# Phase A: per-group layer-norm statistics pipelined with the tanh/transpose/projection loop, value evacuation moved to the scalar engine, input-load semaphores cut to two

A Trainium2 kernel in raw Bass, reviewed for correctness before it was run.

## The reference

~~~python
import numpy as np
import jax
import jax.numpy as jnp
def _softmax(x, axis=-1):
    return jax.nn.softmax(x, axis=axis)
def _gelu(x):
    return jax.nn.gelu(x, approximate=True)
def _silu(x):
    return jax.nn.silu(x)
def _sigmoid(x):
    return jax.nn.sigmoid(x)
def _layernorm(x, axis=-1, eps=1e-05):
    m = jnp.mean(x, axis=axis, keepdims=True)
    v = jnp.var(x, axis=axis, keepdims=True)
    return (x - m) / jnp.sqrt(v + eps)
def _scatter_add(tgt, idx, src, axis=0):
    return tgt.at[idx].add(src)
def _segment_sum(src, seg, n):
    return jax.ops.segment_sum(src, seg, n)
kernel_name = 'mk_seq_preln_d2_jaxref_r4_398adb'
def setup_inputs(seed: int=0):
    np.random.seed(seed)
    _w = jnp.asarray
    def _L0_attn_setup():
        import jax, jax.numpy as jnp
        import numpy as np
        B, L, D, H = (4, 1024, 256, 16)
        LN_EPS = 1e-05
        def _gated_delta_rule(q, k, v, lam, beta, d):
            def step(S, inp):
                k_t, v_t, q_t = inp
                S = lam * S
                u = beta * (v_t - jnp.einsum('kv,k->v', S, k_t))
                S = S + k_t[:, None] * u[None, :]
                o = jnp.einsum('kv,k->v', S, q_t)
                return (S, o)
            def scan_one(k_h, v_h, q_h):
                S0 = jnp.zeros((d, d), dtype=q.dtype)
                _, o = jax.lax.scan(step, S0, (k_h, v_h, q_h))
                return o
            return jax.vmap(scan_one)(k, v, q)
        key = jax.random.key(seed)
        k0, k1 = jax.random.split(key, 2)
        x = jax.random.normal(k0, (B, L, D), dtype=jnp.float32)
        W = jax.random.normal(k1, (D, D), dtype=jnp.float32) / jnp.sqrt(D).astype(jnp.float32)
        ln_gamma = jnp.ones((D,), dtype=jnp.float32)
        ln_beta = jnp.zeros((D,), dtype=jnp.float32)
        eta = jnp.asarray(0.01, dtype=jnp.float32)
        lam_logit = jnp.asarray(np.log(0.99) - np.log(0.01), dtype=jnp.float32)
        return {'x': x, 'W': W, 'ln_gamma': ln_gamma, 'ln_beta': ln_beta, 'eta': eta, 'lam_logit': lam_logit}
    _L0_attn_in = _L0_attn_setup()
    def _L0_ffn_setup():
        import jax, jax.numpy as jnp
        import numpy as np
        H = 256
        I = 128
        E = 8
        TOPK = 2
        NGROUP = 4
        TOPKG = 2
        SCALE = 1.0
        B, S = (4, 256)
        def _gate(xf, gate_weight, bias):
            T = xf.shape[0]
            logits = xf @ gate_weight.T
            scores = jax.nn.sigmoid(logits)
            scores_for_choice = scores + bias[None, :]
            gsz = E // NGROUP
            grp = scores_for_choice.reshape(T, NGROUP, gsz)
            group_scores = jax.lax.top_k(grp, 2)[0].sum(-1)
            _, group_idx = jax.lax.top_k(group_scores, TOPKG)
            rows = jnp.arange(T)[:, None]
            group_mask = jnp.zeros((T, NGROUP), xf.dtype).at[rows, group_idx].set(1.0)
            score_mask = jnp.broadcast_to(group_mask[:, :, None], (T, NGROUP, gsz)).reshape(T, E)
            tmp_scores = jnp.where(score_mask > 0, scores_for_choice, 0.0)
            _, topk_idx = jax.lax.top_k(tmp_scores, TOPK)
            topk_weight = jnp.take_along_axis(scores, topk_idx, axis=1)
            if TOPK > 1:
                topk_weight = topk_weight / (topk_weight.sum(-1, keepdims=True) + 1e-20)
            topk_weight = topk_weight * SCALE
            return (topk_idx, topk_weight)
        key = jax.random.key(seed)
        k0, k1, k2, k3, k4 = jax.random.split(key, 5)
        return {'hidden_states': jax.random.normal(k0, (B, S, H), jnp.float32), 'gate_weight': jax.random.normal(k1, (E, H), jnp.float32) * (1.0 / np.sqrt(H)), 'e_score_correction_bias': jnp.zeros((E,), jnp.float32), 'gate_proj': jax.random.normal(k2, (E, I, H), jnp.float32) * 0.02, 'up_proj': jax.random.normal(k3, (E, I, H), jnp.float32) * 0.02, 'down_proj': jax.random.normal(k4, (E, H, I), jnp.float32) * 0.02}
    _L0_ffn_in = _L0_ffn_setup()
    def _L1_attn_setup():
        import jax, jax.numpy as jnp
        import numpy as np
        B, T, E, H = (2, 512, 256, 16)
        D = E // H
        key = jax.random.key(seed)
        k = jax.random.split(key, 6)
        return {'x': jax.random.normal(k[0], (B, T, E), dtype=jnp.float32), 'w_att_val': jax.random.normal(k[1], (H, D, D), dtype=jnp.float32) * (6.0 / D) ** 0.5, 'wv_w': jax.random.normal(k[2], (E, E), dtype=jnp.float32) * E ** (-0.5), 'wv_b': jnp.zeros((E,), dtype=jnp.float32), 'out_w': jax.random.normal(k[3], (E, E), dtype=jnp.float32) * E ** (-0.5), 'out_b': jnp.zeros((E,), dtype=jnp.float32)}
    _L1_attn_in = _L1_attn_setup()
    def _L1_ffn_setup():
        import jax, jax.numpy as jnp
        import numpy as np
        DIM = 256
        HIDDEN = 768
        SCALE = 1.0 / 127.0
        def _dequant(w_int, dtype):
            return w_int.astype(dtype) * jnp.asarray(SCALE, dtype)
        key = jax.random.key(seed)
        k_x, k_g, k_u, k_d = jax.random.split(key, 4)
        x = jax.random.normal(k_x, (4, 512, DIM), dtype=jnp.float32)
        w_gate = jax.random.randint(k_g, (HIDDEN, DIM), -127, 128, dtype=jnp.int32)
        w_up = jax.random.randint(k_u, (HIDDEN, DIM), -127, 128, dtype=jnp.int32)
        w_down = jax.random.randint(k_d, (DIM, HIDDEN), -127, 128, dtype=jnp.int32)
        return {'x': x, 'w_gate': w_gate, 'w_up': w_up, 'w_down': w_down}
    _L1_ffn_in = _L1_ffn_setup()
    _d = {'L0_attn_x': _L0_attn_in['x'], 'L0_attn_W': _L0_attn_in['W'], 'L0_attn_ln_gamma': _L0_attn_in['ln_gamma'], 'L0_attn_ln_beta': _L0_attn_in['ln_beta'], 'L0_attn_eta': _L0_attn_in['eta'], 'L0_attn_lam_logit': _L0_attn_in['lam_logit'], 'L0_ffn_gate_weight': _L0_ffn_in['gate_weight'], 'L0_ffn_e_score_correction_bias': _L0_ffn_in['e_score_correction_bias'], 'L0_ffn_gate_proj': _L0_ffn_in['gate_proj'], 'L0_ffn_up_proj': _L0_ffn_in['up_proj'], 'L0_ffn_down_proj': _L0_ffn_in['down_proj'], 'L1_attn_w_att_val': _L1_attn_in['w_att_val'], 'L1_attn_wv_w': _L1_attn_in['wv_w'], 'L1_attn_wv_b': _L1_attn_in['wv_b'], 'L1_attn_out_w': _L1_attn_in['out_w'], 'L1_attn_out_b': _L1_attn_in['out_b'], 'L1_ffn_w_gate': _L1_ffn_in['w_gate'], 'L1_ffn_w_up': _L1_ffn_in['w_up'], 'L1_ffn_w_down': _L1_ffn_in['w_down']}
    _x0 = _d['L0_attn_x']
    _d['L0_attn_x'] = jax.random.normal(jax.random.fold_in(jax.random.key(seed), 1), (2, 2048, 256), dtype=_x0.dtype)
    del _x0
    return _d
def reference(L0_attn_x, L0_attn_W, L0_attn_ln_gamma, L0_attn_ln_beta, L0_attn_eta, L0_attn_lam_logit, L0_ffn_gate_weight, L0_ffn_e_score_correction_bias, L0_ffn_gate_proj, L0_ffn_up_proj, L0_ffn_down_proj, L1_attn_w_att_val, L1_attn_wv_w, L1_attn_wv_b, L1_attn_out_w, L1_attn_out_b, L1_ffn_w_gate, L1_ffn_w_up, L1_ffn_w_down):
    def _L0_attn_ref(x, W, ln_gamma, ln_beta, eta, lam_logit):
        import jax, jax.numpy as jnp
        import numpy as np
        B, L, D, H = (4, 1024, 256, 16)
        LN_EPS = 1e-05
        def _gated_delta_rule(q, k, v, lam, beta, d):
            def step(S, inp):
                k_t, v_t, q_t = inp
                S = lam * S
                u = beta * (v_t - jnp.einsum('kv,k->v', S, k_t))
                S = S + k_t[:, None] * u[None, :]
                o = jnp.einsum('kv,k->v', S, q_t)
                return (S, o)
            def scan_one(k_h, v_h, q_h):
                S0 = jnp.zeros((d, d), dtype=q.dtype)
                _, o = jax.lax.scan(step, S0, (k_h, v_h, q_h))
                return o
            return jax.vmap(scan_one)(k, v, q)
        Bx, Lx, Dx = x.shape
        d = Dx // H
        lam = jax.nn.sigmoid(lam_logit)
        beta = eta * (1.0 - lam) / d
        x_act = jnp.tanh(x)
        static_out = jnp.einsum('bld,ed->ble', x_act, W)
        def to_heads(t):
            return t.reshape(Bx, Lx, H, d).transpose(0, 2, 1, 3).reshape(Bx * H, Lx, d)
        q = to_heads(x_act)
        k = q
        v = to_heads(static_out)
        o = _gated_delta_rule(q, k, v, lam, beta, d)
        o_dyn = o.reshape(Bx, H, Lx, d).transpose(0, 2, 1, 3).reshape(Bx, Lx, Dx)
        y = static_out + o_dyn
        mu = jnp.mean(y, axis=-1, keepdims=True)
        var = jnp.mean(jnp.square(y - mu), axis=-1, keepdims=True)
        return (y - mu) * jax.lax.rsqrt(var + LN_EPS) * ln_gamma + ln_beta
    def _L0_ffn_ref(hidden_states, gate_weight, e_score_correction_bias, gate_proj, up_proj, down_proj):
        import jax, jax.numpy as jnp
        import numpy as np
        H = 256
        I = 128
        E = 8
        TOPK = 2
        NGROUP = 4
        TOPKG = 2
        SCALE = 1.0
        B, S = (4, 256)
        def _gate(xf, gate_weight, bias):
            T = xf.shape[0]
            logits = xf @ gate_weight.T
            scores = jax.nn.sigmoid(logits)
            scores_for_choice = scores + bias[None, :]
            gsz = E // NGROUP
            grp = scores_for_choice.reshape(T, NGROUP, gsz)
            group_scores = jax.lax.top_k(grp, 2)[0].sum(-1)
            _, group_idx = jax.lax.top_k(group_scores, TOPKG)
            rows = jnp.arange(T)[:, None]
            group_mask = jnp.zeros((T, NGROUP), xf.dtype).at[rows, group_idx].set(1.0)
            score_mask = jnp.broadcast_to(group_mask[:, :, None], (T, NGROUP, gsz)).reshape(T, E)
            tmp_scores = jnp.where(score_mask > 0, scores_for_choice, 0.0)
            _, topk_idx = jax.lax.top_k(tmp_scores, TOPK)
            topk_weight = jnp.take_along_axis(scores, topk_idx, axis=1)
            if TOPK > 1:
                topk_weight = topk_weight / (topk_weight.sum(-1, keepdims=True) + 1e-20)
            topk_weight = topk_weight * SCALE
            return (topk_idx, topk_weight)
        Bv, Sv, Hv = hidden_states.shape
        xf = hidden_states.reshape(-1, Hv).astype(jnp.float32)
        topk_idx, topk_weight = _gate(xf, gate_weight.astype(jnp.float32), e_score_correction_bias.astype(jnp.float32))
        y = jnp.zeros_like(xf)
        for e in range(E):
            combine_w = jnp.where(topk_idx == e, topk_weight, 0.0).sum(-1)
            g = xf @ gate_proj[e].T
            u = xf @ up_proj[e].T
            o = jax.nn.silu(g) * u @ down_proj[e].T
            y = y + combine_w[:, None] * o
        return y.reshape(Bv, Sv, Hv)
    def _L1_attn_ref(x, w_att_val, wv_w, wv_b, out_w, out_b):
        import jax, jax.numpy as jnp
        import numpy as np
        B, T, E, H = (2, 512, 256, 16)
        D = E // H
        b, t, e = x.shape
        h, d, _ = w_att_val.shape
        x_h = x.reshape(b, t, h, d).transpose(0, 2, 1, 3)
        xw = jnp.einsum('bhtd,hde->bhte', x_h, w_att_val)
        att = jnp.einsum('bhte,bhse->bhts', xw, x_h) / jnp.sqrt(jnp.asarray(d, x.dtype))
        att = jax.nn.softmax(att, axis=-1)
        vx = x @ wv_w.T + wv_b
        vx = vx.reshape(b, t, h, d).transpose(0, 2, 1, 3)
        o = jnp.einsum('bhts,bhsd->bhtd', att, vx)
        o = o.transpose(0, 2, 1, 3).reshape(b, t, e)
        return o @ out_w.T + out_b
    def _L1_ffn_ref(x, w_gate, w_up, w_down):
        import jax, jax.numpy as jnp
        import numpy as np
        DIM = 256
        HIDDEN = 768
        SCALE = 1.0 / 127.0
        def _dequant(w_int, dtype):
            return w_int.astype(dtype) * jnp.asarray(SCALE, dtype)
        wg = _dequant(w_gate, x.dtype)
        wu = _dequant(w_up, x.dtype)
        wd = _dequant(w_down, x.dtype)
        gate = jnp.einsum('bsd,hd->bsh', x, wg)
        up = jnp.einsum('bsd,hd->bsh', x, wu)
        h = jax.nn.silu(gate) * up
        return jnp.einsum('bsh,dh->bsd', h, wd)
    x = L0_attn_x
    x = x + _L0_attn_ref(_layernorm(x, axis=-1), L0_attn_W, L0_attn_ln_gamma, L0_attn_ln_beta, L0_attn_eta, L0_attn_lam_logit)
    x = x + _L0_ffn_ref(_layernorm(x, axis=-1), L0_ffn_gate_weight, L0_ffn_e_score_correction_bias, L0_ffn_gate_proj, L0_ffn_up_proj, L0_ffn_down_proj)
    x = x + _L1_attn_ref(_layernorm(x, axis=-1), L1_attn_w_att_val, L1_attn_wv_w, L1_attn_wv_b, L1_attn_out_w, L1_attn_out_b)
    x = x + _L1_ffn_ref(_layernorm(x, axis=-1), L1_ffn_w_gate, L1_ffn_w_up, L1_ffn_w_down)
    return x
_drawn_inputs = setup_inputs
def setup_inputs(seed=0):
    import zlib
    import numpy as np
    out = dict(_drawn_inputs(seed))
    spreads = {'L0_attn_ln_gamma': (1.0, 0.2),
     'L0_attn_ln_beta': (0.0, 0.1),
     'L0_ffn_e_score_correction_bias': (0.0, 0.8),
     'L1_attn_wv_b': (0.0, 0.1),
     'L1_attn_out_b': (0.0, 0.1)}
    factors = {'L0_ffn_gate_weight': 7.122,
     'L0_ffn_gate_proj': 6.071,
     'L0_ffn_up_proj': 5.973,
     'L0_ffn_down_proj': 6.006}
    for name, (base, spread) in spreads.items():
        noise = np.random.default_rng([zlib.crc32(name.encode()), seed]).standard_normal(out[name].shape)
        drawn = base * np.exp(spread * noise) if base else spread * noise
        out[name] = jnp.asarray(drawn.astype(out[name].dtype))
    for name, factor in factors.items():
        out[name] = (out[name] * factor).astype(out[name].dtype)
    return out
~~~

## The kernel before

This version passed the check below.

Parts that the change does not touch are left out, as marked.

~~~python
import numpy as np
import concourse.bass as bass
from concourse import mybir
from contextlib import ExitStack
P = 128
ALU = mybir.AluOpType
ACT = mybir.ActivationFunctionType
AX = mybir.AxisListType
F32 = mybir.dt.float32
BF16 = mybir.dt.bfloat16
I32 = mybir.dt.int32
F32R = mybir.dt.float32r
B, L, D, H = 2, 2048, 256, 16
d = D // H
BL = B * L
NT = BL // P
TPB = L // P
KC = D // P
GT = 4
NG = NT // GT
GTOK = GT * P
EPS = 1e-5
C = 8
VG = 4
VW = d // VG
NQ = L // (P // (B * H))
QB = NQ // C
SEG = 256
NSEG = L // SEG
QT = SEG // 4
QBLK = QT // C
SR = SEG // 4
NE, I_E = 8, 128
NGRP = 4
HID = 768
HC = HID // P
FSCALE = 1.0 / 127.0
MAGIC = float(0x5F3759DF)
class Chain:
    def __init__(self, eng, sem):
        self.eng, self.sem, self.n = eng, sem, 0
    def link(self, ins):
        self.n += 1
        ins.then_inc(self.sem, 1)
        self.eng.wait_ge(self.sem, self.n)
    def clear(self):
        self.eng.sem_clear(self.sem)
        self.n = 0
def rstd(dve, ch, mv, ve, ti, tj, t, rs, nm):
    ch.link(dve.tensor_scalar(ve, mv[:, :, 1], EPS, None, ALU.add))
    ch.link(dve.tensor_scalar(ti, ve.bitcast(I32), 1, None, ALU.arith_shift_right))
    ch.link(dve.tensor_scalar(tj, ti, -1.0, MAGIC, ALU.mult, ALU.add))
    r = tj.bitcast(F32)
    for step in range(3):
        ch.link(dve.tensor_tensor(t, r, r, ALU.mult))
        ch.link(dve.scalar_tensor_tensor(t, t, -0.5, ve, ALU.mult, ALU.mult))
        ch.link(dve.scalar_tensor_tensor(rs, t, 1.5, r, ALU.add, ALU.mult))
        r = rs
    return dve.scalar_tensor_tensor(nm, mv[:, :, 0], -1.0, rs, ALU.mult, ALU.mult)
def phase_a(nc, T, x_in, wT_in, kh, vh):
    X, ident = T["X"], T["ident"]
    with ExitStack() as c:
        sb = lambda n, s, dt=F32: c.enter_context(nc.sbuf_tensor("a_" + n, s, dt))
        sem = lambda n: c.enter_context(nc.semaphore("a_" + n))
        wT = sb("wT", [P, KC, D])
        st = sb("st", [P, NT, 6]); mv = sb("mv", [P, NT, 2])
        ve = sb("ve", [P, NT]); ti = sb("ti", [P, NT], I32); tj = sb("tj", [P, NT], I32); tt = sb("tt", [P, NT])
        rs = sb("rs", [P, NT]); nm = sb("nm", [P, NT])
        xa = sb("xa", [P, 2, GT, D]); xaT = sb("xaT", [P, 2, KC, GTOK]); vs = sb("vs", [P, 2, GT, D])
        psT = c.enter_context(nc.psum_tensor("a_psT", [P, 2, KC, GTOK], F32))
        psV = c.enter_context(nc.psum_tensor("a_psV", [P, 2, GT, D], F32))
        x_loaded = [sem(f"x_loaded{g}") for g in range(NG)]
        w_loaded = sem("w_loaded")
        chain = sem("chain"); stats = sem("stats")
        tanh_done = sem("tanh_done"); turned = sem("turned"); turned_kept = sem("turned_kept")
        v_done = sem("v_done"); v_kept = sem("v_kept")
        k_stored = [sem(f"k_stored{i}") for i in range(2)]
        v_stored = [sem(f"v_stored{i}") for i in range(2)]
        block = c.enter_context(nc.Block())
        @block.sync
        def _(sp):
            xt = x_in.rearrange("(n p) c -> p n c", p=P)
            sp.dma_start(X[:, 0:GT], xt[:, 0:GT]).then_inc(x_loaded[0], 16)
            sp.dma_start(wT[:], wT_in.rearrange("(k p) n -> p k n", p=P)).then_inc(w_loaded, 16)
            sp.dma_start(ident[:], T["ident_in"]).then_inc(w_loaded, 16)
            for g in range(1, NG):
                sp.dma_start(X[:, GT * g:GT * (g + 1)], xt[:, GT * g:GT * (g + 1)]).then_inc(x_loaded[g], 16)
            with sp.Fori(0, NG // 2) as i:
                for par in range(2):
                    g = 2 * i + par
                    sp.wait_ge(tanh_done, g * GT + GT)
                    for j in range(GT):
                        t0 = g * GTOK + j * P
                        sp.dma_start(kh[:, bass.ds(t0, P), :].rearrange("h t e -> t h e"),
                                     xa[:, par, j].rearrange("p (h e) -> p h e", h=H)).then_inc(k_stored[par], 16)
                    sp.wait_ge(v_kept, g + 1)
                    for j in range(GT):
                        t0 = g * GTOK + j * P
                        sp.dma_start(vh[:, bass.ds(t0, P), :].rearrange("h t e -> t h e"),
                                     vs[:, par, j].rearrange("p (h e) -> p h e", h=H)).then_inc(v_stored[par], 16)
            for par in range(2):
                sp.wait_ge(k_stored[par], NG // 2 * GT * 16 + GT * 16)
                sp.wait_ge(v_stored[par], NG // 2 * GT * 16 + GT * 16)
        @block.vector
        def _(dve):
            for par in range(2):
                dve.sem_inc(v_stored[par], GT * 16)
            ch = Chain(dve, chain)
            for g in range(NG):
                dve.wait_ge(x_loaded[g], 16)
                for n in range(GT * g, GT * g + GT):
                    last = nc.vector.bn_stats(st[:, n], X[:, n])
                ch.link(last)
                for n in range(GT * g, GT * g + GT):
                    last = nc.vector.bn_aggr(mv[:, n], st[:, n])
            ch.link(last)
            rstd(nc.vector, ch, mv[:], ve[:], ti[:], tj[:], tt[:], rs[:], nm[:]).then_inc(stats, 1)
            with dve.Fori(0, NG // 2) as i:
                for par in range(2):
                    g = 2 * i + par
                    dve.wait_ge(turned, g + 1)
                    nc.vector.tensor_copy(xaT[:, par], psT[:, par]).then_inc(turned_kept, 1)
                    dve.wait_ge(v_done, g + 1)
                    dve.wait_ge(v_stored[par], i * (GT * 16) + GT * 16)
                    nc.vector.tensor_copy(vs[:, par], psV[:, par]).then_inc(v_kept, 1)
        @block.scalar
        def _(act):
            for par in range(2):
                act.sem_inc(k_stored[par], GT * 16)
            act.wait_ge(stats, 1)
            with act.Fori(0, NG // 2) as i:
                for par in range(2):
                    g = 2 * i + par
                    act.wait_ge(k_stored[par], i * (GT * 16) + GT * 16)
                    act.wait_ge(turned_kept, g + 1)
                    for j in range(GT):
                        n = g * GT + j
                        nc.scalar.activation(xa[:, par, j], X[:, bass.ds(n, 1), :].rearrange("p a c -> p (a c)"), ACT.Tanh,
                                             bias=nm[:, bass.ds(n, 1)], scale=rs[:, bass.ds(n, 1)]).then_inc(tanh_done, 1)
        @block.tensor
        def _(pe):
            pe.sem_inc(turned_kept, 2)
            pe.wait_ge(w_loaded, 32)
            with pe.Fori(0, NG // 2) as i:
                for par in range(2):
                    g = 2 * i + par
                    pe.wait_ge(tanh_done, g * GT + GT)
                    pe.wait_ge(turned_kept, g + 1)
                    for k in range(KC):
                        for j in range(GT):
                            last = nc.tensor.transpose(psT[:, par, k, j * P:(j + 1) * P],
                                                       xa[:, par, j, k * P:(k + 1) * P], ident[:])
                    last.then_inc(turned, 1)
                    pe.wait_ge(turned_kept, g + 3)
                    for j in range(GT):
                        for k in range(KC):
                            last = nc.tensor.matmul(psV[:, par, j], xaT[:, par, k, j * P:(j + 1) * P], wT[:, k],
                                                    start=(k == 0), stop=(k == KC - 1))
                    last.then_inc(v_done, 1)
def head_quarters(ap, b):
    return ap[:, b * L:(b + 1) * L].rearrange("h (q t) e -> h q (t e)", q=L // NQ)
def phase_b(nc, T, eta_in, logit_in, kh, vh, kd, kt, tm, vg, w1):
    lam_c = T["lam_c"]
    with ExitStack() as c:
        sb = lambda n, s, dt=F32: c.enter_context(nc.sbuf_tensor("b_" + n, s, dt))
        sem = lambda n: c.enter_context(nc.semaphore("b_" + n))
        HB = QB // 2
        HQ = NQ // 2
        SQ = NQ // 8
        OWN = (2, 4)
        rows = [i for i in range(1, C) if i not in OWN]
        Kq = sb("Kq", [P, NQ, d]); Vq = sb("Vq", [P, NQ, d]); S1 = sb("S1", [P, NQ * d])
        prod = sb("prod", [P, 2, HB * (C - 1) * d]); own = sb("own", [P, HB * max(OWN) * d])
        sq = sb("sq", [P, 2, SQ, d])
        N = sb("N", [P, QB, C, C]); Tm = sb("Tm", [P, QB, C, C])
        ksq = sb("ksq", [P, NQ])
        s_in = sb("s_in", [P, 2]); s_t = sb("s_t", [P, 4])
        pw = sb("pw", [P, C]); pwK = sb("pwK", [P, C]); cN = sb("cN", [P, C, C])
        scal_loaded = sem("scal_loaded"); k_loaded = [sem(f"k_loaded{hf}") for hf in range(2)]; v_loaded = sem("v_loaded")
        chain = sem("chain"); pchain = sem("pchain")
        expz = sem("expz"); zeroed = sem("zeroed"); powers = sem("powers")
        prod_ready = sem("prod_ready"); prod_used = sem("prod_used"); sq_ready = sem("sq_ready"); sq_used = sem("sq_used")
        vg_ready = sem("vg_ready"); vg_stored = sem("vg_stored")
        kd_ready = sem("kd_ready"); kt_ready = sem("kt_ready"); tm_ready = sem("tm_ready"); w1_ready = sem("w1_ready")
# ... lines 185 to 225 left out
        def _(act):
            a = nc.scalar
            act.wait_ge(scal_loaded, 32)
            a.activation(s_t[:, 0:1], s_in[:, 0:1], ACT.Exp, scale=-1.0).then_inc(expz, 1)
            act.wait_ge(v_loaded, 32)
            a.activation(S1[:].rearrange("p (g t w) -> p g t w", g=VG, w=VW),
                         Vq[:].rearrange("p t (g w) -> p g t w", g=VG), ACT.Copy).then_inc(vg_ready, 1)
            act.wait_ge(k_loaded[1], 32)
            act.wait_ge(powers, 1)
            act.wait_ge(vg_ready, 1)
            for i in range(C):
                last = a.activation(Vq[:].rearrange("p (n i) e -> p n i e", i=C)[:, :, i], Kb[:, :, i], ACT.Copy, scale=pw[:, i:i + 1])
            last.then_inc(kd_ready, 1)
            for i in range(NQ // SQ):
# ... lines 240 to 243 left out
            for i in range(C):
                last = a.activation(S1[:].rearrange("p (n i e) -> p n i e", i=C, e=d)[:, :, i], Kb[:, :, i], ACT.Copy, scale=pwK[:, i:i + 1])
            last.then_inc(kt_ready, 1)
        @block.gpsimd
        def _(pool):
# ... lines 249 to 255 left out
            for hf in range(2):
                pool.wait_ge(k_loaded[hf], 32)
                for i in rows:
# ... lines 259 to 261 left out
                    m += 1
        @block.vector
        def _(dve):
            v = nc.vector
            ch = Chain(dve, chain)
            dve.wait_ge(expz, 1)
# ... lines 268 to 286 left out
            for hf in range(2):
# ... lines 288 to 300 left out
                for i in range(1, C):
                    t = own[:, 0:HB * i * i].rearrange("p (n j k) -> p n j k", n=HB, j=i)
                    ch.link(v.tensor_tensor(t, N[:, nb, i:i + 1, 0:i].to_broadcast([P, HB, i, i]),
                                            Tm[:, nb, 0:i, 0:i].rearrange("p n k j -> p n j k"), ALU.mult))
                    ins = v.tensor_reduce(Tm[:, nb, i, 0:i], t, AX.X, ALU.add, negate=True)
                    if i < C - 1:
                        ch.link(ins)
# ... lines 308 to 312 left out
def phase_c(nc, T, W, kd, kt, tm, vg, vh, w1, ug, yd, xp, qp, vx):
    X, ident, lam_c = T["X"], T["ident"], T["lam_c"]
    with ExitStack() as c:
        sb = lambda n, s, dt=F32: c.enter_context(nc.sbuf_tensor("c_" + n, s, dt))
        ps = lambda n, s: c.enter_context(nc.psum_tensor("c_" + n, s, F32))
        sem = lambda n: c.enter_context(nc.semaphore("c_" + n))
# ... lines 319 to 325 left out
        Y = sb("Y", [P, GT, D]); xn = sb("xn", [P, GT, D]); xnT = sb("xnT", [P, KC, GTOK])
        st = sb("st", [P, GT, 6]); mv = sb("mv", [P, GT, 2])
        ve = sb("ve", [P, GT]); ti = sb("ti", [P, GT], I32); tj = sb("tj", [P, GT], I32); tt = sb("tt", [P, GT])
        rs = [sb(f"rs{i}", [P, GT]) for i in range(3)]; nm = [sb(f"nm{i}", [P, GT]) for i in range(3)]
        gw = sb("gw", [P, KC, NE]); wg = sb("wg", [P, KC, NE, I_E]); wu = sb("wu", [P, KC, NE, I_E]); wd = sb("wd", [P, NE, D])
        ez = sb("ez", [P, GT, NE]); e1 = sb("e1", [P, GT, NE]); sco = sb("sco", [P, GT, NE]); sfc = sb("sfc", [P, GT, NE])
# ... lines 332 to 337 left out
        vst = sb("vst", [P, H, GT, 32])
        psT = ps("psT", [P, KC, GTOK]); psGU = ps("psGU", [P, 2, GTOK]); psB = ps("psB", [P, 2, GTOK]); psY = ps("psY", [P, GT, D])
        seg_loaded = [sem(f"seg_loaded{q}") for q in range(4)]
        u_stored = [sem(f"u_stored{q}") for q in range(4)]
# ... lines 342 to 344 left out
        stats1 = sem("stats1"); normed1 = sem("normed1"); x1_done = sem("x1_done")
        stats2 = sem("stats2"); normed2 = sem("normed2"); turned = sem("turned"); turned_kept = sem("turned_kept")
        logits = sem("logits"); exp_done = sem("exp_done"); weights = sem("weights")
        gu_done = sem("gu_done"); gu_kept = sem("gu_kept"); wb_done = sem("wb_done"); wb_kept = sem("wb_kept")
        h_done = sem("h_done"); down_done = sem("down_done")
        stats3 = sem("stats3"); stats3_seen = sem("stats3_seen"); x2_seen = sem("x2_seen"); normed3 = sem("normed3"); turned3 = sem("turned3"); turned3_kept = sem("turned3_kept")
        q_done = sem("q_done"); v_done = sem("v_done"); v_kept = sem("v_kept"); staged = sem("staged")
        high = sem("high"); rested = sem("rested"); mid = sem("mid"); low_done = sem("low_done"); d_stored = sem("d_stored")
        WLOADS = 16 * 13
        D_SHARE = 16 * 7 * B
# ... lines 355 to 357 left out
        def _(sp):
# ... lines 359 to 401 left out
            def store_operands(u):
                sp.wait_ge(v_kept, u + 1)
                sp.wait_ge(low_done, u + 1)
                for b in range(B):
# ... lines 406 to 417 left out
            for q in range(4):
                load_quarter(0, q)
            for dst, src in ((gam, W["gamma"]), (bet, W["beta"]), (gbias, W["bias"])):
                sp.dma_start(dst[:], src.to_broadcast([P, src.shape[1]])).then_inc(w_loaded, 16)
            sp.dma_start(low[:].rearrange("p i j -> p (i j)"), W["low"].to_broadcast([P, NE * NE])).then_inc(w_loaded, 16)
# ... lines 423 to 430 left out
            after_segment(1)
            with sp.Fori(2, NSEG) as s:
                after_segment(s)
                store_operands(s - 2)
# ... lines 435 to 440 left out
            sp.wait_ge(d_stored, NSEG * D_SHARE + D_SHARE)
        @block.vector
        def _(dve):
            v = nc.vector
            ch = Chain(dve, chain)
            S3 = S[:].rearrange("p (w k) -> p w k", w=VW)
# ... lines 447 to 455 left out
            def block_step(s, q, i):
                t = slice(C * i, C * i + C)
                u = ub[:, q, t]
                HW = VW // 2
# ... lines 460 to 470 left out
                if i == QBLK - 1:
                    dve.wait_ge(chain, ch.n)
                    dve.sem_inc(quarter_done, 1)
                    behind[:] = [0, 0]
            def stats(src, i, signal):
                for j in range(GT):
                    last = v.bn_stats(st[:, j], src(j))
                ch.link(last)
                for j in range(GT):
                    last = v.bn_aggr(mv[:, j], st[:, j])
                ch.link(last)
                rstd(v, ch, mv[:], ve[:], ti[:], tj[:], tt[:], rs[i][:], nm[i][:]).then_inc(signal, 1)
            def ranks(x, n, out):
                ge, gt = cge[:, :, 0:n, 0:n], cgt[:, :, 0:n, 0:n]
# ... lines 485 to 507 left out
            def slot(u, n):
                if n == 0:
                    dve.wait_ge(y_loaded, u * (16 * B) + 16 * B)
                    stats(lambda j: Y[:, j], 0, stats1)
                if n == 1:
                    dve.wait_ge(x1_done, u + 1)
                    stats(lambda j: X4[:, j // 2, bass.ds(2 * u + j % 2, 1)].rearrange("p a c -> p (a c)"), 1, stats2)
                if n == 2:
                    dve.wait_ge(exp_done, u + 1)
                    gate()
                if n == 3:
# ... lines 519 to 521 left out
                    dve.wait_ge(moe_done, u + 2)
                    dve.sem_inc(x2_seen, 1)
                    stats(lambda j: X4[:, j // 2, bass.ds(2 * u + j % 2, 1)].rearrange("p a c -> p (a c)"), 2, stats3)
            def segment(s, slots):
                for q in range(4):
# ... lines 527 to 534 left out
            SLOTS = [7, 12, 16, 31]
            ch.link(v.memset(ones[:], 1.0))
            dve.sem_inc(moe_done, 1)
            ch.link(v.memset(S[:], 0.0))
            segment(0, False)
            with dve.Fori(1, NSEG) as s:
                dve.wait_ge(w_loaded, WLOADS)
                ch.clear()
                segment(s, True)
            dve.wait_ge(w_loaded, WLOADS)
            ch.clear()
            for n in range(4):
                slot(NSEG - 1, n)
        def loops(eng, body):
            with eng.Fori(0, NSEG) as u:
                body(u)
        @block.gpsimd
        def _(pool):
# ... lines 553 to 555 left out
            g_.memset(vst[:, :, :, d:d + 1], 1.0).then_inc(staged, 1)
            ch.clear()
            pool.wait_ge(w_loaded, WLOADS)
            def operands(u):
# ... lines 560 to 566 left out
            def group(u):
# ... lines 568 to 577 left out
                for e in range(NE):
# ... lines 579 to 582 left out
                    g_.tensor_tensor(hh[:, e % 2], sg[:, e % 2], uu[:, e % 2], ALU.mult).then_inc(h_done, 1)
                ch.clear()
                operands(u)
            loops(pool, group)
        @block.scalar
        def _(act):
            a = nc.scalar
            act.sem_inc(d_stored, D_SHARE)
            act.wait_ge(staged, 1)
            def operands(u):
                act.wait_ge(stats3, u + 1)
                act.sem_inc(stats3_seen, 1)
                for j in range(GT):
                    xj = X4[:, j // 2, bass.ds(2 * u + j % 2, 1)].rearrange("p a c -> p (a c)")
                    last = a.activation(xn[:, j], xj, ACT.Identity, bias=nm[2][:, j:j + 1], scale=rs[2][:, j:j + 1])
                last.then_inc(normed3, 1)
                act.wait_ge(turned3, u + 1)
                a.activation(xnT[:], psT[:], ACT.Copy).then_inc(turned3_kept, 1)
                act.wait_ge(d_stored, u * D_SHARE + D_SHARE)
                a.activation(part[:, 0, 0], psT[:], ACT.Copy).then_inc(high, 1)
                act.wait_ge(q_done, u + 1)
                a.activation(qf[:], psGU[:], ACT.Copy)
                a.activation(part[:, 1, 0], psGU[:], ACT.Copy).then_inc(high, 1)
                for i in range(2):
                    act.wait_ge(rested, u * 2 + (i + 1))
                    a.activation(part[:, i, 1], rest[:, i], ACT.Copy).then_inc(mid, 1)
                act.wait_ge(v_done, u + 1)
                a.activation(vst[:, :, :, 0:d].rearrange("p h t e -> p t h e"),
                             psB[:].rearrange("p a (j h e) -> p (a j) h e", h=H, e=d), ACT.Copy).then_inc(v_kept, 1)
            def group(u):
                act.wait_ge(stats1, u + 1)
                for j in range(GT):
                    last = a.activation(Y[:, j], Y[:, j], ACT.Identity, bias=nm[0][:, j:j + 1], scale=rs[0][:, j:j + 1])
                last.then_inc(normed1, 1)
                act.wait_ge(stats2, u + 1)
                for j in range(GT):
                    xj = X4[:, j // 2, bass.ds(2 * u + j % 2, 1)].rearrange("p a c -> p (a c)")
                    last = a.activation(xn[:, j], xj, ACT.Identity, bias=nm[1][:, j:j + 1], scale=rs[1][:, j:j + 1])
                last.then_inc(normed2, 1)
                act.wait_ge(turned, u + 1)
                a.activation(xnT[:], psT[:], ACT.Copy).then_inc(turned_kept, 1)
                act.wait_ge(logits, u + 1)
                a.activation(ez[:], psT[:, 0, 0:GT * NE].rearrange("p (t e) -> p t e", e=NE), ACT.Exp, scale=-1.0).then_inc(exp_done, 1)
                for e in range(NE):
                    act.wait_ge(gu_done, u * NE + (e + 1))
                    if e >= 2:
                        act.wait_ge(h_done, u * NE + (e - 1))
                    a.activation(sg[:, e % 2], psGU[:, 0], ACT.Silu)
                    a.activation(uu[:, e % 2], psGU[:, 1], ACT.Copy).then_inc(gu_kept, 1)
                    act.wait_ge(wb_done, u * NE + (e + 1))
                    a.activation(wb[:, e % 2], psB[:, e % 2], ACT.Copy).then_inc(wb_kept, 1)
                operands(u)
            loops(act, group)
        @block.tensor
        def _(pe):
            t = nc.tensor
            pe.wait_ge(w_loaded, WLOADS)
            psV = psB[:].rearrange("p a (j c) -> p (a j) c", c=D)
            def operands(u):
                pe.wait_ge(normed3, u + 1)
                for k in range(KC):
                    for j in range(GT):
                        last = t.transpose(psT[:, k, j * P:(j + 1) * P], xn[:, j, k * P:(k + 1) * P], ident[:])
                last.then_inc(turned3, 1)
                pe.wait_ge(turned3_kept, u + 1)
                for k in range(KC):
                    last = t.matmul(psGU[:, k], wa[:, k], xnT[:, k], start=True, stop=True)
                last.then_inc(q_done, 1)
                for j in range(GT):
                    for k in range(KC):
                        t.matmul(psV[:, j], xnT[:, k, j * P:(j + 1) * P], wv[:, k], start=(k == 0), stop=False)
                    last = t.matmul(psV[:, j], ones[:], vbias[:], start=False, stop=True)
                last.then_inc(v_done, 1)
            def group(u):
                pe.wait_ge(normed2, u + 1)
                pe.wait_ge(moe_done, u + 1)
                for k in range(KC):
                    for j in range(GT):
                        last = t.transpose(psT[:, k, j * P:(j + 1) * P], xn[:, j, k * P:(k + 1) * P], ident[:])
                last.then_inc(turned, 1)
                pe.wait_ge(turned_kept, u + 1)
                for j in range(GT):
                    for k in range(KC):
                        last = t.matmul(psT[:, 0, j * NE:(j + 1) * NE], xnT[:, k, j * P:(j + 1) * P], gw[:, k],
                                        start=(k == 0), stop=(k == KC - 1))
                last.then_inc(logits, 1)
# ... lines 669 to 675 left out
                def spread(e):
# ... lines 677 to 680 left out
                    for j in range(GT):
                        last = t.matmul(psB[:, e % 2, j * P:(j + 1) * P], wt[:, j, e:e + 1].to_broadcast([P, P]), ident[:],
                                        start=True, stop=True)
                    last.then_inc(wb_done, 1)
                def down(e):
                    pe.wait_ge(h_done, u * NE + (e + 1))
                    for j in range(GT):
                        last = t.matmul(psY[:, j], hh[:, e % 2, j * P:(j + 1) * P], wd[:, e],
                                        start=(e == 0 and j % 2 == 0), stop=(e == NE - 1), skip_group_check=True)
                    last.then_inc(down_done, 1)
                for e in range(NE):
# ... lines 692 to 698 left out
NH = B * H
KR = 6 * d
SPLIT_Q = (0, 0, 0, 1, 1, 2)
SPLIT_X = (0, 1, 2, 0, 1, 0)
RING = 4
KT = L // P
QC = 512
NQC = L // QC
MB = 3
LEAD = 8
def phase_e(nc, T, W, xp, qp, vx):
    ident, O2 = T["ident"], T["O2"]
    with ExitStack() as c:
        sb = lambda n, s, dt=F32: c.enter_context(nc.sbuf_tensor("e_" + n, s, dt))
        ps = lambda n, s: c.enter_context(nc.psum_tensor("e_" + n, s, F32))
        sem = lambda n: c.enter_context(nc.semaphore("e_" + n))
        wi = sb("wi", [P, 3, KC * HID], I32)
        XS = [sb(f"XS{i}", [P, L], BF16) for i in range(RING)]
        QS = [sb(f"QS{i}", [P, L], BF16) for i in range(RING)]
# ... lines 718 to 722 left out
        MT = [sb(f"MT{i}", [P, 3, 32], BF16) for i in range(2)]
# ... lines 724 to 733 left out
        SHARE = 16 * 12
        MT_OF = KT * NQC
        TURN_KT = 2
        TURN_AT = (TURN_KT + LEAD + 1) * NQC
        def place(c):
            return c if c < TURN_AT else c + 1
        def heads(body):
            def run(eng):
                body(0, 0)
                with eng.Fori(0, NH // RING - 1) as i:
                    for k in range(RING):
                        body(i * RING + (1 + k), (1 + k) % RING)
# ... lines 746 to 751 left out
        def _(sp):
# ... lines 753 to 784 left out
            heads(head)(sp)
        @block.vector
        def _(dve):
            v = nc.vector
            ch = Chain(dve, chain)
            v.memset(M3[:], 0.0)
# ... lines 791 to 798 left out
            def tile_max(n, r, t):
# ... lines 800 to 802 left out
                if t == KT - 1:
                    dve.wait_ge(max_used, n * MT_OF + MT_OF)
                    if is_there(n - 1):
                        dve.wait_ge(m_split, n)
                    v.tensor_reduce(mneg[:], mx[r % 2][:], AX.X, ALU.max, negate=True).then_inc(m_whole, 1)
            def turn_max(n, r):
                dve.wait_ge(m_split, n + 1)
# ... lines 810 to 821 left out
            for t in range(LEAD):
                tile_max(1, 1, t)
                if t == 0:
                    turn_max(0, 0)
            ch.clear()
            def head(n, r):
                for kt in range(KT):
# ... lines 829 to 833 left out
                    if kt == TURN_KT and is_there(n - 1):
                        norm(n - 1)
                ch.clear()
            heads(head)(dve)
            norm(NH - 1)
        @block.gpsimd
        def _(pool):
# ... lines 841 to 847 left out
            def head(n, r):
# ... lines 849 to 854 left out
                g_.tensor_tensor(M3[:, 2, 0:KT], mr[:], M3[:, 1, 0:KT], ALU.subtract).then_inc(m_split, 1)
                ch.clear()
                if isinstance(n, int) and n == 0:
                    convert_weights()
            heads(head)(pool)
        @block.scalar
        def _(act):
            a = nc.scalar
            def keep_output(n, r):
                act.wait_ge(av_done, n * KT + KT)
                a.activation(oT[r % 2][:], psO[:], ACT.Copy).then_inc(o_kept, 1)
            def head(n, r):
                for kt in range(KT):
                    if not isinstance(n, int) or n * KT + kt >= 2:
                        act.wait_ge(av_done, n * KT + (kt - 1))
                    for half in range(2):
                        act.wait_ge(scores, n * (2 * KT) + (2 * kt + half + 1))
                        a.activation(Pt[kt % 2][:, half * 2 * QC:(half + 1) * 2 * QC], psS[half][:].rearrange("p a c -> p (a c)"),
                                     ACT.Exp, scale=float(d) ** -0.5).then_inc(exp_done, 1)
                    if kt == 0 and is_there(n - 1):
                        keep_output(n - 1, r + 1)
# ... lines 876 to 878 left out
        def _(pe):
            t_ = nc.tensor
            def for_max(n, r, t, q):
# ... lines 882 to 892 left out
                t_.matmul(psM[at % MB][:], QS[r % RING][0:KR, t * P:(t + 1) * P], XS[r % RING][0:KR, q * QC:(q + 1) * QC],
                          start=True, stop=True).then_inc(max_ready, 1)
            def for_exp(n, r, kt, half, wait):
                if wait is not None:
                    pe.wait_ge(exp_done, wait)
                for q in range(2):
                    q0 = (half * 2 + q) * QC
                    last = t_.matmul(psS[half][:, q], XS[r % RING][:, kt * P:(kt + 1) * P], QS[r % RING][:, q0:q0 + QC],
                                     start=True, stop=True)
                last.then_inc(scores, 1)
            def times_values(n, r, kt):
# ... lines 904 to 954 left out
def phase_f(nc, T, W, out):
    X, ident, O2, wg, wu, wd = T["X"], T["ident"], T["O2"], T["wg"], T["wu"], T["wd"]
    with ExitStack() as c:
        sb = lambda n, s, dt=F32: c.enter_context(nc.sbuf_tensor("f_" + n, s, dt))
        ps = lambda n, s: c.enter_context(nc.psum_tensor("f_" + n, s, F32))
        sem = lambda n: c.enter_context(nc.semaphore("f_" + n))
        ow = sb("ow", [P, KC, D]); obias = sb("obias", [P, D])
        ot = sb("ot", [P, GT, D]); otT = sb("otT", [P, KC, GTOK]); xn = sb("xn", [P, GT, D])
        xh = sb("xh", [P, 2, KC, GTOK], F32R)
        st = sb("st", [P, GT, 6]); mv = sb("mv", [P, GT, 2])
        ve = sb("ve", [P, GT]); ti = sb("ti", [P, GT], I32); tj = sb("tj", [P, GT], I32); tt = sb("tt", [P, GT])
        rs = sb("rs", [P, GT]); nm = sb("nm", [P, GT])
        sg = sb("sg", [P, 2, GTOK]); hf = sb("hf", [P, 2, GTOK]); hp = sb("hp", [P, 2, 2, GTOK], F32R)
        yo = sb("yo", [P, GT, D])
        psT = ps("psT", [P, KC, GTOK]); psY = ps("psY", [P, GT, D])
        psG = [ps(f"psG{i}", [P, GTOK]) for i in range(2)]; psU = [ps(f"psU{i}", [P, GTOK]) for i in range(2)]
        psP = psT[:].rearrange("p k (j c) -> p (k j) c", c=D)
        w_loaded = sem("w_loaded"); chain = sem("chain")
        gathered = sem("gathered"); turned_o = sem("turned_o"); kept_o = sem("kept_o"); biased = sem("biased"); projected = sem("projected")
        stats = sem("stats"); normed = sem("normed"); turned = sem("turned"); high = sem("high"); low = sem("low")
        g_done = sem("g_done"); silu_done = sem("silu_done"); h_done = sem("h_done"); hh_done = sem("hh_done"); hl_done = sem("hl_done")
        down_done = sem("down_done"); y_done = sem("y_done"); stored = sem("stored")
        block = c.enter_context(nc.Block())
        GB = NG // B
        def groups(eng, first, step):
            o2 = lambda b, i: O2[:, b * H:(b + 1) * H, bass.ds(i * GT, GT), :]
            first(0, o2(0, 0))
            for b in range(B):
                with eng.Fori(0, GB - 1) as i:
                    step(i + b * GB, (i + (b * GB + 1), o2(b, i + 1)))
                step(b * GB + GB - 1, ((b + 1) * GB, o2(b + 1, 0)) if b < B - 1 else None)
        @block.sync
        def _(sp):
            sp.dma_start(ow[:], W["owT"].rearrange("(k p) n -> p k n", p=P)).then_inc(w_loaded, 16)
            sp.dma_start(obias[:], W["out_b"].to_broadcast([P, D])).then_inc(w_loaded, 16)
            with sp.Fori(0, NG) as g:
                sp.wait_ge(y_done, g + 2)
                sp.dma_start(out[bass.ds(g * GTOK, GTOK)].rearrange("(j p) c -> p j c", p=P), yo[:]).then_inc(stored, 16)
            sp.wait_ge(stored, NG * 16 + 16)
        @block.gpsimd
        def _(pool):
            pool.wait_ge(w_loaded, 32)
            with pool.Fori(0, NG) as g:
                xs = X[:, bass.ds(g * GT, GT)]
                nc.gpsimd.tensor_tensor(xs, xs, obias[:].unsqueeze(1).to_broadcast([P, GT, D]), ALU.add).then_inc(biased, 1)
        @block.scalar
        def _(act):
            a = nc.scalar
            def gather(g, o2):
                a.activation(ot[:].rearrange("p t (h e) -> p t h e", h=H), o2.rearrange("p h t e -> p t h e"), ACT.Copy).then_inc(gathered, 1)
            def keep(g):
                act.wait_ge(turned_o, g + 1)
                a.activation(otT[:], psT[:], ACT.Copy).then_inc(kept_o, 1)
            def norm(g):
                act.wait_ge(stats, g + 1)
                for j in range(GT):
                    last = a.activation(xn[:, j], X[:, bass.ds(g * GT + j, 1)].rearrange("p a c -> p (a c)"), ACT.Identity,
                                        bias=nm[:, j:j + 1], scale=rs[:, j:j + 1])
                last.then_inc(normed, 1)
            def round_high(g):
                act.wait_ge(turned, g + 1)
                a.activation(xh[:, 0], psT[:], ACT.Copy).then_inc(high, 1)
            def first(g, o2):
                gather(g, o2)
# ... lines 1019 to 1021 left out
            def step(g, after):
                for m in range(HC):
                    act.wait_ge(g_done, g * HC + (m + 1))
                    a.activation(sg[:, m % 2], psG[m % 2][:], ACT.Silu, scale=FSCALE).then_inc(silu_done, 1)
                    if after and m == HC - 1:
                        round_high(after[0])
                    act.wait_ge(h_done, g * HC + (m + 3))
                    act.wait_ge(down_done, g * HC + (m + 1))
                    a.activation(hp[:, m % 2, 0], hf[:, m % 2], ACT.Copy).then_inc(hh_done, 1)
                    if after and m == 0:
                        gather(*after)
# ... lines 1033 to 1038 left out
        def _(dve):
# ... lines 1040 to 1044 left out
            def residual(g):
# ... lines 1046 to 1051 left out
                return last
            def moments(g, after_stats):
                ch.link(after_stats)
                for j in range(GT):
                    last = v.bn_aggr(mv[:, j], st[:, j])
                ch.link(last)
                rstd(v, ch, mv[:], ve[:], ti[:], tj[:], tt[:], rs[:], nm[:]).then_inc(stats, 1)
            def round_low(g):
                dve.wait_ge(high, g + 1)
                v.tensor_tensor(xh[:, 1], psT[:], xh[:, 0], ALU.subtract).then_inc(low, 1)
            def first(g, o2):
                moments(g, residual(g))
# ... lines 1064 to 1140 left out
def build(nc, a, out):
    scratch = lambda n, s, dt=F32: nc.dram_tensor(n, s, dt, kind="Internal").ap()
    with ExitStack() as c:
        sb = lambda n, s, dt=F32: c.enter_context(nc.sbuf_tensor(n, s, dt))
        T = {"ident_in": a["ident"]}
# ... lines 1146 to 1188 left out
def kernel(**inputs):
# ... lines 1190 to 1193 left out
    args = {n[3:]: nc.dram_tensor(n, v.shape, mybir.dt.from_np(v.dtype), kind="ExternalInput").ap() for n, v in arrays.items()}
    out = nc.dram_tensor("out", (BL, D), F32, kind="ExternalOutput").ap()
# ... lines 1196 to 1199 left out
~~~

## The change

Phase A used to compute the layer-norm statistics of all 32 token tiles before the first tanh could start. The change computes them per group of four tiles, two groups ahead, inside the vector engine's main loop, with `rs` and `nm` double-buffered by parity. The PSUM evacuation of the projected values moves from the vector to the scalar engine, which interleaves it with the tanh work in the order keys 0, keys 1, values 0, keys 2, values 1 and so on. The input loads now share two semaphores, with each load issued only after the previous load on its semaphore has landed.

~~~diff
--- before.py
+++ after.py
@@ -62,15 +62,15 @@
     with ExitStack() as c:
         sb = lambda n, s, dt=F32: c.enter_context(nc.sbuf_tensor("a_" + n, s, dt))
         sem = lambda n: c.enter_context(nc.semaphore("a_" + n))
         wT = sb("wT", [P, KC, D])
-        st = sb("st", [P, NT, 6]); mv = sb("mv", [P, NT, 2])
-        ve = sb("ve", [P, NT]); ti = sb("ti", [P, NT], I32); tj = sb("tj", [P, NT], I32); tt = sb("tt", [P, NT])
-        rs = sb("rs", [P, NT]); nm = sb("nm", [P, NT])
+        st = sb("st", [P, GT, 6]); mv = sb("mv", [P, GT, 2])
+        ve = sb("ve", [P, GT]); ti = sb("ti", [P, GT], I32); tj = sb("tj", [P, GT], I32); tt = sb("tt", [P, GT])
+        rs = [sb(f"rs{i}", [P, GT]) for i in range(2)]; nm = [sb(f"nm{i}", [P, GT]) for i in range(2)]
         xa = sb("xa", [P, 2, GT, D]); xaT = sb("xaT", [P, 2, KC, GTOK]); vs = sb("vs", [P, 2, GT, D])
         psT = c.enter_context(nc.psum_tensor("a_psT", [P, 2, KC, GTOK], F32))
         psV = c.enter_context(nc.psum_tensor("a_psV", [P, 2, GT, D], F32))
-        x_loaded = [sem(f"x_loaded{g}") for g in range(NG)]
+        x_loaded = [sem(f"x_loaded{i}") for i in range(2)]
         w_loaded = sem("w_loaded")
         chain = sem("chain"); stats = sem("stats")
         tanh_done = sem("tanh_done"); turned = sem("turned"); turned_kept = sem("turned_kept")
         v_done = sem("v_done"); v_kept = sem("v_kept")
@@ -79,13 +79,15 @@
         block = c.enter_context(nc.Block())
         @block.sync
         def _(sp):
             xt = x_in.rearrange("(n p) c -> p n c", p=P)
-            sp.dma_start(X[:, 0:GT], xt[:, 0:GT]).then_inc(x_loaded[0], 16)
+            for g in range(2):
+                sp.dma_start(X[:, GT * g:GT * (g + 1)], xt[:, GT * g:GT * (g + 1)]).then_inc(x_loaded[g], 16)
             sp.dma_start(wT[:], wT_in.rearrange("(k p) n -> p k n", p=P)).then_inc(w_loaded, 16)
             sp.dma_start(ident[:], T["ident_in"]).then_inc(w_loaded, 16)
-            for g in range(1, NG):
-                sp.dma_start(X[:, GT * g:GT * (g + 1)], xt[:, GT * g:GT * (g + 1)]).then_inc(x_loaded[g], 16)
+            for g in range(2, NG):
+                sp.wait_ge(x_loaded[g % 2], g // 2 * 16)
+                sp.dma_start(X[:, GT * g:GT * (g + 1)], xt[:, GT * g:GT * (g + 1)]).then_inc(x_loaded[g % 2], 16)
             with sp.Fori(0, NG // 2) as i:
                 for par in range(2):
                     g = 2 * i + par
                     sp.wait_ge(tanh_done, g * GT + GT)
@@ -102,42 +104,60 @@
                 sp.wait_ge(k_stored[par], NG // 2 * GT * 16 + GT * 16)
                 sp.wait_ge(v_stored[par], NG // 2 * GT * 16 + GT * 16)
         @block.vector
         def _(dve):
-            for par in range(2):
-                dve.sem_inc(v_stored[par], GT * 16)
+            v = nc.vector
             ch = Chain(dve, chain)
-            for g in range(NG):
-                dve.wait_ge(x_loaded[g], 16)
-                for n in range(GT * g, GT * g + GT):
-                    last = nc.vector.bn_stats(st[:, n], X[:, n])
+            def moments(g, par, i):
+                dve.wait_ge(x_loaded[par], i * 16 + 16)
+                for j in range(GT):
+                    last = v.bn_stats(st[:, j], X[:, bass.ds(g * GT + j, 1)].rearrange("p a c -> p (a c)"))
                 ch.link(last)
-                for n in range(GT * g, GT * g + GT):
-                    last = nc.vector.bn_aggr(mv[:, n], st[:, n])
-            ch.link(last)
-            rstd(nc.vector, ch, mv[:], ve[:], ti[:], tj[:], tt[:], rs[:], nm[:]).then_inc(stats, 1)
-            with dve.Fori(0, NG // 2) as i:
+                for j in range(GT):
+                    last = v.bn_aggr(mv[:, j], st[:, j])
+                ch.link(last)
+                rstd(v, ch, mv[:], ve[:], ti[:], tj[:], tt[:], rs[par][:], nm[par][:]).then_inc(stats, 1)
+            def pair(i, more):
                 for par in range(2):
                     g = 2 * i + par
                     dve.wait_ge(turned, g + 1)
-                    nc.vector.tensor_copy(xaT[:, par], psT[:, par]).then_inc(turned_kept, 1)
-                    dve.wait_ge(v_done, g + 1)
-                    dve.wait_ge(v_stored[par], i * (GT * 16) + GT * 16)
-                    nc.vector.tensor_copy(vs[:, par], psV[:, par]).then_inc(v_kept, 1)
+                    v.tensor_copy(xaT[:, par], psT[:, par]).then_inc(turned_kept, 1)
+                    if more:
+                        moments(g + 2, par, i + 1)
+                ch.clear()
+            for par in range(2):
+                moments(par, par, 0)
+            ch.clear()
+            with dve.Fori(0, NG // 2 - 1) as i:
+                pair(i, True)
+            pair(NG // 2 - 1, False)
         @block.scalar
         def _(act):
+            a = nc.scalar
             for par in range(2):
                 act.sem_inc(k_stored[par], GT * 16)
-            act.wait_ge(stats, 1)
-            with act.Fori(0, NG // 2) as i:
-                for par in range(2):
-                    g = 2 * i + par
-                    act.wait_ge(k_stored[par], i * (GT * 16) + GT * 16)
-                    act.wait_ge(turned_kept, g + 1)
-                    for j in range(GT):
-                        n = g * GT + j
-                        nc.scalar.activation(xa[:, par, j], X[:, bass.ds(n, 1), :].rearrange("p a c -> p (a c)"), ACT.Tanh,
-                                             bias=nm[:, bass.ds(n, 1)], scale=rs[:, bass.ds(n, 1)]).then_inc(tanh_done, 1)
+                act.sem_inc(v_stored[par], GT * 16)
+            def keys(g, par, i):
+                act.wait_ge(stats, g + 1)
+                act.wait_ge(k_stored[par], i * (GT * 16) + GT * 16)
+                act.wait_ge(turned_kept, g + 1)
+                for j in range(GT):
+                    a.activation(xa[:, par, j], X[:, bass.ds(g * GT + j, 1), :].rearrange("p a c -> p (a c)"), ACT.Tanh,
+                                 bias=nm[par][:, j:j + 1], scale=rs[par][:, j:j + 1]).then_inc(tanh_done, 1)
+            def values(g, par, i):
+                act.wait_ge(v_done, g + 1)
+                act.wait_ge(v_stored[par], i * (GT * 16) + GT * 16)
+                a.activation(vs[:, par], psV[:, par], ACT.Copy).then_inc(v_kept, 1)
+            keys(0, 0, 0)
+            with act.Fori(0, NG // 2 - 1) as i:
+                keys(2 * i + 1, 1, i)
+                values(2 * i, 0, i)
+                keys(2 * i + 2, 0, i + 1)
+                values(2 * i + 1, 1, i)
+            i = NG // 2 - 1
+            keys(2 * i + 1, 1, i)
+            values(2 * i, 0, i)
+            values(2 * i + 1, 1, i)
         @block.tensor
         def _(pe):
             pe.sem_inc(turned_kept, 2)
             pe.wait_ge(w_loaded, 32)
~~~

## The check

The check is the build for the chip, then a run in the instruction-level simulator with its race detector on. The run must end, and the outputs must be finite and agree with the reference within bounds. The ways it can end:

A. it passes
B. a data race: two accesses to the same memory (SBUF, PSUM or DRAM) that nothing orders, a PSUM bank conflict among them
C. a semaphore race: a wait that different increments can meet, or an increment or clear that is not ordered with a wait and can change what the wait sees
D. deadlock or hang: instructions wait on each other for ever, whether the build finds the cycle, the simulator stops, or the run times out
E. NaN or inf turns up in an output or on the way
F. wrong values: finite, but they differ from the reference by more than the check allows
G. a read of memory that was never written or still holds another tile's data, or an access out of bounds
H. the build refuses the kernel: no space, an operand or instruction that the hardware rules do not allow, or a check of the builder such as low-precision accumulation
I. the chip stops the program with an error

## The review, before the run

Sizes: NG = 8 groups, GT = 4. ACT and DVE now loop three times with a peeled part, while PE and SP still loop four times.

**psV reuse (the least trusted place).** DVE used to evacuate psV, and PE's `pe.wait_ge(turned_kept, g + 3)` covered its reuse. ACT now reads psV, and no PE wait names `v_kept`. ACT's order is K0, K1, V0, K2, V1, K3, V2, K4, V3, K5, V4, K6, V5, K7, V6, V7, so V(g-2) always precedes K(g). PE waits `tanh_done, g * GT + GT` before group g. The (4g+4)-th increment is the last tanh of K(g), so V(g-2) has finished by in-order completion on ACT. The passing code already relies on this order, for example `sg` before `uu` with one `gu_kept`. Each parity of psV is 4 KiB, two whole banks, so reading one parity while PE writes the other shares no bank.

**xaT reuse.** DVE no longer waits on `v_done`. Matmul(g-2) still reaches the copy of group g: `v_done` → V(g-2) → K(g) → `tanh_done` → transposes(g) → `turned` → DVE. PE program order gives the same result.

**rs/nm by parity.** `moments(g + 2, par, i + 1)` follows `dve.wait_ge(turned, g + 1)`. Those transposes waited for all of K(g), the last reader of `rs[par]` and `nm[par]`. The producer side is `stats`, which counts one per group in order against `stats, g + 1`.

**st, mv, ve, ti, tj, tt.** These are now shared by every group, on DVE alone. Every step is linked except the final `nm` operation, which reads `mv`. The next group's `bn_stats` link completes before `bn_aggr` rewrites `mv`. Phase C's `stats` has the same form.

**chain.** Each `moments` makes 1+1+3+9 = 14 links, so 28 per trip. `ch.clear()` precedes the loop and ends each trip, so the static wait values start from zero. Every increment has been waited for by DVE itself before the clear.

**x_loaded.** Load g raises its semaphore to (g//2+1)·16. SP waits `g // 2 * 16` before issuing it, so only one load per semaphore is in flight. The Trainium skill page "DMA: Bandwidth & Descriptors" warns that two DMAs in flight on one semaphore can fill each other's count; that cannot happen here. DVE waits i·16+16, which matches. Groups 0 and 1 come from the prologue and 2 to 7 from the loop (largest g+2 = 7, largest tile index 31).

**k_stored and v_stored.** Each starts with 64 from ACT and gains 64 per trip. The waits are i·64+64, and the (g, par, i) arguments agree in all calls, including `keys(2 * i + 2, 0, i + 1)` and the tail. SP's final 320 = 64+4·64. Moving the initial `v_stored` increment to ACT puts it before ACT's own waits and any value store.

**xa reuse.** K(g) waits for the stores of k(g-2) and for `turned_kept, g + 1`, as before.

**Deadlock.** K(g) needs moments(g), which DVE finishes after copy(g-2). It also needs V(g-2), hence matmul(g-2), hence copy(g-2). SP issues k(g-2) after v(g-3), and V(g-3) precedes K(g-1). V(g) needs v(g-2) stored, which SP issues after V(g-2). Every dependency points backwards. SP's extra load waits depend only on DMA completion.

**Shapes, build and reads.** `rs[par][:, j:j + 1]` and the `bass.ds(...).rearrange` slices have the form used in phases C and F, also with integer indices. SBUF use and semaphore count fall. All statistics columns are written before they are read, and X is fully loaded before the phase ends.

**Numerics.** Each tile has the same arithmetic as before. The value copy is fp32 PSUM to fp32 SBUF through `ACT.Copy`. The skill page "ScalarE: Activation LUTs" says copy is present in every table set.

Chances: A 92%, B 3%, C 1.5%, D 1.5%, E 0.3%, F 0.7%, G 0.3%, H 0.6%, I 0.1%.

Forecast: A

## The result

The version passed the check.

## An earlier try

An earlier version of this change deadlocked:

~~~text
DeadlockException: Deadlock detected!
simulate(): machine quiescent with 49 timeline(s) still parked — deadlock:
  core 0 I-12307: parked on SemWait { wait: SyncWait { sync_type: semaphore, id: 104, ant_name: Some("a_stats"), wait_mode: sem_ge_reg, wait_value: None, wait_reg: Some("Activation_tmp_472") }, receive_overhead_ns: 4 }
  core 0 I-151: parked on SemWait { wait: SyncWait { sync_type: semaphore, id: 109, ant_name: Some("a_v_kept"), wait_mode: sem_ge_reg, wait_value: None, wait_reg: Some("SP_tmp_148") }, receive_overhead_ns: 0 }
  core 0 I-292: parked on SemWait { wait: SyncWait { sync_type: semaphore, id: 103, ant_name: Some("a_chain"), wait_mode: sem_ge_imm, wait_value: Some(29), wait_reg: None }, receive_overhead_ns: 7 }
  core 0 I-293: parked on DeviceAcquire { device: Engine { engine: DVE, component: WAIT_STAGE }, role: OTHER, parts: DeviceParts { mask: 65535, mode: 0 } }
  core 0 I-294: parked on DeviceAcquire { device: Engine { engine: DVE, component: WAIT_STAGE }, role: OTHER, parts: DeviceParts { mask: 65535, mode: 0 } }
[cut]
~~~

From that version to this one:

~~~diff
--- before.py
+++ after.py
@@ -120,18 +120,19 @@
                 for par in range(2):
                     g = 2 * i + par
                     dve.wait_ge(turned, g + 1)
                     v.tensor_copy(xaT[:, par], psT[:, par]).then_inc(turned_kept, 1)
                     if more:
                         moments(g + 2, par, i + 1)
                 ch.clear()
             for par in range(2):
                 moments(par, par, 0)
+            ch.clear()
             with dve.Fori(0, NG // 2 - 1) as i:
                 pair(i, True)
             pair(NG // 2 - 1, False)
         @block.scalar
         def _(act):
             a = nc.scalar
             for par in range(2):
                 act.sem_inc(k_stored[par], GT * 16)
                 act.sem_inc(v_stored[par], GT * 16)
~~~

## Which parts matter

Each of these was run through the same check:

- the change without its part at lines 83 to 87 (from `sp.dma_start(X[:, 0:GT], xt[:, 0:GT]).then_inc(x_loaded[0], 16)`) of the kernel before: was refused by the build ("IndexError: list index out of range /   line 1214, in kernel: build(nc, args, out) /   line 1172, in build: phase_a(nc, T, a["x"], a["wT"], kh, vh)")

## Why

**The chain semaphore across the loop (decided by the earlier try).** `Chain.link` fixes each wait value when the code is built, from `self.n`. One `moments` makes 14 links: one after `bn_stats`, one after `bn_aggr`, and three plus nine in `rstd`. The two prologue calls therefore leave `self.n` at 28.

In this version `ch.clear()` stands between the prologue and `with dve.Fori(0, NG // 2 - 1) as i:`. The loop body is built with waits 1 to 28, and the clear at the end of `pair` makes every later trip start from zero too.

The earlier try lacked only that line, so its body was built with waits 29 to 56. In its first trip the semaphore starts at 28, and the first link raises it to 29, which passes. The clear at the end of that trip then zeroes the semaphore. In the second trip the first link raises it to 1, and the wait for 29 can never be met.

In code order, the waiter is the first `ch.link(last)` in the body's `moments`. The 28 increments it counts on stand earlier, in the prologue, which does not run again, and the clear that discards them stands later, at the end of the body. The tool names this wait: "a_chain", `sem_ge_imm`, `wait_value: Some(29)`.

The other two named waits follow from it by count. `stats` stops at 4, so ACT parks in `keys(2 * i + 2, 0, i + 1)` of its second trip, which needs 5. V3 stands after that call on ACT, so SP parks on `v_kept`.

**The input loads.** `x_loaded` now holds two semaphores. The run that kept the old load lines was refused with "IndexError: list index out of range", because they index up to `x_loaded[7]`. That shows that the shortened declaration cannot stand with the old loads.

It does not show that `sp.wait_ge(x_loaded[g % 2], g // 2 * 16)` is needed. By reading, that wait leaves only one load in flight per semaphore, so the vector engine's wait for i·16+16 can only be met by its own group. Without it, two loads could fill one count (not run).

**psV.** Its reader moved to ACT, and no PE wait names `v_kept`. PE's `pe.wait_ge(tanh_done, g * GT + GT)` needs the fourth tanh of K(g). In ACT's order K0, K1, V0, K2, V1, and so on to V7, V(g-2) always stands before K(g). Moving `values(2 * i, 0, i)` below `keys(2 * i + 2, 0, i + 1)` would leave PE free to overwrite a parity of psV that ACT has not read (not run).

**rs and nm by parity.** `moments(g + 2, par, i + 1)` follows `dve.wait_ge(turned, g + 1)`. Those transposes waited for all tanh of group g, the last readers of that parity. With one buffer instead of two, group g+2's statistics could overwrite those that group g+1's tanh still read (not run).

**Counts for the stores.** ACT's two `sem_inc` calls give each `k_stored` and `v_stored` 64 at the start, and each of SP's four trips adds 64 per parity. SP's final wait for 320 is met exactly.

**What is not settled.** Only the missing clear and the mismatched load lines were tried. The pass shows that the psV, rs/nm and store orderings hold in the simulator. It does not show which single line each depends on, nor that the change saves time.

## On a chip

No chip run is shown. The reuse of psV rests on ACT finishing V(g-2) before the increments of K(g). The Trainium skill page "PSUM — Partial Sum Buffer" calls ScalarE's queue strict FIFO and says that a matmul overlapping a read of its bank and quadrant ends in an error and wrong data, so that order is the point to watch on hardware.

## The review in hindsight

The forecast was right. The step that carried most was the chain count: 14 links per `moments`, 28 per trip, and "`ch.clear()` precedes the loop and ends each trip, so the static wait values start from zero". The earlier try lacked exactly that clear and deadlocked on the wait for 29, which is 28 prologue links plus one.

The review named psV as the least trusted place and closed it with ACT's full order from K0 to V7, which together with PE's `tanh_done` wait is what protects psV once the reader has moved. No run with that order altered is shown, so that part rests on reading plus the pass.

The x_loaded paragraph also holds by count. The run with the old load lines neither supports nor weakens it, since that build stopped on a list index. No real flaw appears in the review.

## What to carry to other kernels

When a helper fixes semaphore wait values at build time and a loop body ends by clearing that semaphore, both the helper's count and the semaphore must also be zero on entry to the loop. Follow the first and the second trip separately: a missing clear before the loop can pass the first trip and hang in the second. When a list of semaphores is shortened, change every line that indexes it in the same edit, and check for each wait on a shared semaphore that any DMA outside the count it waits for is issued only after a wait for the counted ones to land.
